# A change to a kernel

A Trainium2 kernel in raw Bass. Each change is traced through the code before it is run; then its result is given, and at the end why.

## The inputs

From the reference program:

~~~python
kernel_name = 'mk_gps_d1_gnn_r32_8f5331'
~~~

The reference program's inputs, by name, type and shape:

~~~text
x: float32 [3125, 256]
src: int32 [53125]
dst: int32 [53125]
L0_gnn_W_qkv: float32 [256, 768]
L0_gnn_b_qkv: float32 [768]
L0_gnn_W_out: float32 [512, 256]
L0_gnn_b_out: float32 [256]
L0_mix_Wq: float32 [256, 256]
L0_mix_bq: float32 [256]
L0_mix_Wk: float32 [256, 256]
L0_mix_bk: float32 [256]
L0_mix_Wv: float32 [256, 256]
L0_mix_bv: float32 [256]
L0_mix_Wfc: float32 [256, 256]
L0_mix_bfc: float32 [256]
L0_ffn_gate_w: float32 [256, 8]
L0_ffn_gate_b: float32 [8]
L0_ffn_w1: float32 [8, 256, 1024]
L0_ffn_b1: float32 [8, 1024]
L0_ffn_w2: float32 [8, 1024, 256]
L0_ffn_b2: float32 [8, 256]
~~~

## The kernel

This version passes the check below. Parts that the changes do not touch are left out, as marked.

~~~python
from contextlib import ExitStack
import concourse.bass as bass
from concourse import mybir
F32 = mybir.dt.float32
F32R = mybir.dt.float32r
BF16 = mybir.dt.bfloat16
I32 = mybir.dt.int32
ALU = mybir.AluOpType
ACT = mybir.ActivationFunctionType
AX = mybir.AxisListType
P = 128
LN_EPS = 1e-5
BIG = 1e30
NAN_TO_NUM = 10000.0
PACK_BITS = 12
# ... lines 16 to 19 left out
CH = 16
# ... lines 21 to 23 left out
class Shapes:
    def __init__(self, x, src, gate_w, w1):
        self.N, self.D = x.shape
# ... lines 27 to 30 left out
        self.DH = self.D // self.H
        self.KD = self.D // P
        self.FT = self.F // P
        self.NB = ceil_div(self.N, P)
        self.NT = self.N - (self.NB - 1) * P
        self.NP = self.NB + self.NB % 2
        self.TE = ceil_div(self.E, P)
        self.TG = ceil_div(self.TE, P)
        self.STEPS = self.TE + self.NB - 1
        self.CJ = ceil_div(self.STEPS, CH)
        self.SPAD = CH * self.CJ
        self.CAP = max(1, -(-5 * self.N // (4 * self.X)))
        assert self.STEPS % U == 0 and self.E % P and self.N < 1 << PACK_BITS
# ... lines 44 to 50 left out
    def __init__(self, eng, sem, start=0):
        self.eng, self.sem, self.n = eng, sem, start
# ... lines 53 to 58 left out
def gps_layer(nc, x, src, dst, W_qkv, b_qkv, W_out, b_out, Wq, bq, Wk, bk, Wv, bv, Wfc, bfc,
# ... lines 60 to 62 left out
    with top:
# ... lines 64 to 68 left out
        t = {
            "ident": keep("ident", [P, P]),
            "ident16": keep("ident16", [P, P], BF16),
# ... lines 72 to 90 left out
            t["wvT"] = sb("wvT", [P, z.KD, z.D])
            t["wfcT"] = sb("wfcT", [P, z.KD, z.D])
            t["wq"] = sb("wq", [P, z.KD, z.D])
            t["wo_x"] = sb("wo_x", [P, z.KD, z.D])
            t["mix_rows"] = sb("mix_rows", [1, 4, z.D])
            t["bq_wide"] = sb("bq_wide", [P, z.KD, P])
            t["blockmask"] = sb("blockmask", [P, P])
            t["gram"] = sb("gram", [P, z.KD, z.D + 1])
            with ExitStack() as qs:
                sb, _, _ = allocators(nc, qs)
                t["wqkv"] = sb("wqkv", [P, z.KD, 3 * z.D])
                t["bqkv"] = sb("bqkv", [P, 3 * z.D])
                t["q3"] = sb("q3", [P, z.NP * 3 * z.D], BF16)
                project_stage(nc, z, t, x, src, dst, W_qkv, b_qkv, W_out, b_out, Wq, bq, Wk, bk, Wv, bv,
                              Wfc, bfc, k_tab)
                score_stage(nc, z, t, k_tab, v_tab, x_buf)
            sb, _, sem = allocators(nc, first)
            t["v_in"] = sb("v_in", [P, U, z.D])
            t["index_v"] = sb("index_v", [P, U], I32)
            t["v_landed"] = [sem(f"v_landed{r}") for r in range(U // 2)]
            softmax_stage(nc, z, t, v_tab)
            t["acc"] = sb("acc", [P, z.NP + 1, z.D + z.H])
            message_stage(nc, z, t, v_tab)
            sublayer_stage(nc, z, t)
        expert_stage(nc, z, t, gate_w, gate_b, w1, b1, w2, b2, x_buf, y_buf, out)
def project_stage(nc, z, t, x, src, dst, W_qkv, b_qkv, W_out, b_out, Wq, bq, Wk, bk, Wv, bv, Wfc, bfc,
                  k_tab):
    N, D, H, KD, NB, NP, NT, E = z.N, z.D, z.H, z.KD, z.NB, z.NP, z.NT, z.E
    W3 = 3 * D // 2
    W2 = 2 * D // 2
    TW = z.TG * P
    LEFT = NP
    FULL, TAIL = E // P, E % P
    XPARTS = 4
    XT = ceil_div(NB - 1, XPARTS)
    with ExitStack() as st:
        sb, ps, sem = allocators(nc, st)
        xt = t["x1"]
        stats = sb("stats", [P, NP + 1, 6])
        mv = sb("mv", [P, NP + 1, 2])
        rstd = sb("rstd", [P, NP + 1])
        var_eps = sb("var_eps", [P, NP + 1])
        minus_half = sb("minus_half", [P, NP + 1])
        xn = sb("xn", [P, 2, D + 2])
        xnT_now = sb("xnT_now", [P, 2, KD, P])
        wqkv, bqkv = t["wqkv"], t["bqkv"]
        qf = sb("qf", [P, 2, D])
        q_rest = sb("q_rest", [P, 2, D])
        k_out_sb = sb("k_out_sb", [P, 2, D])
        zrow = sb("zrow", [1, 512])
        dst_rows = sb("dst_rows", [P, z.TG, P], I32)
        src_rows = sb("src_rows", [P, z.TG, P], I32)
        dst_rows_f = sb("dst_rows_f", [P, z.TG, P])
        pack_rows = sb("pack_rows", [P, z.TG, P])
        dstT = sb("dstT", [P, TW])
        packT = sb("packT", [P, TW])
        pack_diff = sb("pack_diff", [P, LEFT + TW])
        below = sb("below", [P, 2, z.TE])
        count = sb("count", [P, NP])
        count_i = sb("count_i", [P, NP], I32)
        count_t = sb("count_t", [P, NP], I32)
        first_step = sb("first_step", [P, NP])
        first_diag = sb("first_diag", [P, NP])
        first_col = sb("first_col", [P, 1])
        started = sb("started", [P, z.SPAD])
        step_no = sb("step_no", [P, z.SPAD])
        moved = sb("moved", [P, z.SPAD])
        pack_step = sb("pack_step", [P, z.SPAD])
        pack_i = sb("pack_i", [P, z.SPAD], I32)
        dst_i = sb("dst_i", [P, z.SPAD], I32)
        dst_f = sb("dst_f", [P, z.SPAD])
        win_f = sb("win_f", [P, z.SPAD])
        inside = sb("inside", [P, z.SPAD])
        wk = sb("wk", [P, KD, D])
        wv = sb("wv", [P, KD, D])
        wfc = sb("wfc", [P, KD, D])
        bq_col = sb("bq_col", [P, KD])
        gram = t["gram"]
        ps_T = ps("ps_T", [P, 2, 512])
        ps_G = ps("ps_G", [P, KD, 512])
# ... lines 171 to 177 stand in the diff
        gram_done, qkv_done, qkv_free = sem("gram_done"), sem("qkv_done"), sem("qkv_free")
        q_out, k_out = sem("q_out"), sem("k_out")
        q_split = sem("q_split")
        k_sent = [sem("k_sent0"), sem("k_sent1")]
        k_free = sem("k_free")
        tab, tab_rows, tab_turned, tab_counted = sem("tab"), sem("tab_rows"), sem("tab_turned"), sem("tab_counted")
        tab_started = sem("tab_started")
        w_turned, w_copied, gram_out = sem("w_turned"), sem("w_copied"), sem("gram_out")
# ... lines 186 to 195 stand in the diff
                pool.iota(t["lane"][:, :], [[1, P]], base=0, channel_multiplier=0,
# ... lines 197 to 216 stand in the diff
                                   base=0, pattern=[[-H, CH]], channel_multiplier=1).then_inc(selectors, 1)
                pool.wait_ge(selectors, 2)
                pool.affine_select(out=t["csel"][:, :], in_=t["csel"][:, :], compare_op=ALU.is_ge, fill=0.0,
                                   base=H - 1, pattern=[[H, CH]], channel_multiplier=-1).then_inc(selectors, 1)
                pool.memset(t["hsel"][:, :], 0.0).then_inc(selectors, 1)
                for c in range(CH):
                    pool.wait_ge(selectors, 4 + c)
                    pool.affine_select(out=t["hsel"][:, :], in_=t["hsel"][:, :], compare_op=ALU.not_equal,
                                       fill=1.0, base=-H * c, pattern=[[-1, H]],
                                       channel_multiplier=1).then_inc(selectors, 1)
                pool.wait_ge(ln, 2 * NP + 2)
                pool.tensor_scalar(var_eps[:, :], mv[:, :, 1], LN_EPS, None, ALU.add).then_inc(rooted, 1)
                pool.memset(minus_half[:, :], -0.5).then_inc(rooted, 1)
                pool.wait_ge(rooted, 2)
                pool.tensor_tensor(rstd[:, :], var_eps[:, :], minus_half[:, :], ALU.pow).then_inc(ln, 1)
                pool.sem_inc(q_split, 4)
                with pool.Fori(0, NP // 2) as i:
                    for j in range(2):
                        part = [t["q3"][:, bass.ds(i * (2 * 3 * D) + (3 * j + m) * D, D)] for m in range(3)]
                        pool.wait_ge(q_out, i * 4 + (2 * j + 2))
                        pool.sem_inc(passed, 1)
                        pool.tensor_tensor(q_rest[:, j, :], qf[:, j, :], part[0], ALU.subtract).then_inc(q_split, 1)
                        pool.wait_ge(q_split, i * 6 + (3 * j + 5))
                        pool.tensor_copy(part[1], q_rest[:, j, :]).then_inc(q_split, 1)
                        pool.wait_ge(q_split, i * 6 + (3 * j + 6))
                        pool.sem_inc(passed, 1)
# ... lines 243 to 254 stand in the diff
                        .then_inc(edges_in, 16)
                    sp.dma_start(rows_i[0:FULL - G * P, G, :],
# ... lines 257 to 262 stand in the diff
                        sp.dma_start(k_tab[bass.ds(i * (2 * P) + j * P, P), :], k_out_sb[:, j, :])\
                            .then_inc(k_sent[j], 16)
                        sp.wait_ge(k_sent[j], i * 16 + 16)
                        sp.sem_inc(k_free, 1)
            @block.scalar
            def _(act):
                act.dma_start(wqkv[:, :, :], W_qkv.rearrange("(k p) n -> p k n", p=P)).then_inc(w_in, 16)
                act.dma_start(bqkv[:, :], b_qkv.partition_broadcast(P)).then_inc(w_in, 16)
                for w_sb, w in ((wk, Wk), (wv, Wv), (wfc, Wfc), (t["wq"], Wq), (t["wo_x"], W_out[0:D, :]),
                                (t["wo_msg"], W_out[D:2 * D, :])):
                    act.dma_start(w_sb[:, :, :], w.rearrange("(k p) n -> p k n", p=P)).then_inc(mix_in, 16)
                for r, row in enumerate((bk, bv, bfc, b_out)):
                    act.dma_start(t["mix_rows"][:, r, :], row.rearrange("(a n) -> a n", a=1)).then_inc(mix_in, 16)
                with nc.allow_non_contiguous_dma(reason="256 numbers, one per partition"):
                    act.dma_start(bq_col[:, :], bq.rearrange("(k p) -> p k", p=P)).then_inc(mix_in, 16)
                def copy_turned(tile, slot):
                    act.wait_ge(turned, tile + 1)
                    act.activation(xnT_now[:, slot, :, :], ps_T[:, slot, 0:KD * P].rearrange("p (k c) -> p k c", k=KD),
                                   ACT.Copy).then_inc(xnT_ready, 1)
                    act.activation(t["xnT"][:, :, bass.ds(tile * P, P)],
# ... lines 283 to 289 stand in the diff
                        .then_inc(w_copied, 1)
# ... lines 291 to 296 stand in the diff
                        act.wait_ge(qkv_done, tile + 1)
# ... lines 298 to 320 stand in the diff
                dve.scalar_tensor_tensor(out=pack_rows[:, :, :], in0=src_rows[:, :, :], scalar=float(1 << PACK_BITS),
                                         in1=dst_rows[:, :, :], op0=ALU.mult, op1=ALU.add).then_inc(tab_rows, 1)
                dve.wait_ge(tab_turned, 1)
# ... lines 324 to 329 stand in the diff
                    if b % 2 == 0:
                        c.settle()
# ... lines 332 to 337 stand in the diff
                c.add(dve.tensor_scalar(count_t[:, :], count_i[:, :], 7, None, ALU.logical_shift_right))
                c.settle()
                c.add(dve.tensor_copy(count[:, :], count_t[:, :]))
                c.settle()
                c.add(dve.scalar_tensor_tensor(out=first_step[:, :], in0=count[:, :], scalar=1.0,
                                               in1=t["lane"][:, 0:NP], op0=ALU.add, op1=ALU.add))
                c.settle()
                c.add(dve.memset(first_step[:, NB - 1:NP], 1e6))
                c.settle()
                c.add(dve.tensor_tensor(first_diag[:, :], first_step[:, :], t["ident"][:, 0:NP], ALU.mult))
                c.settle()
                c.add(dve.tensor_reduce(first_col[:, :], first_diag[:, :], AX.X, ALU.add))
                c.settle()
                dve.tensor_scalar(started[:, :], step_no[:, :], first_col[:, :], None, ALU.is_ge).then_inc(tab_started, 1)
                dve.wait_ge(tab_counted, 2)
                c.add(dve.tensor_copy(win_f[:, :], ps_qkv[:, 1, 0, 0:z.SPAD]))
                c.settle()
                dve.sem_inc(k_free, 2)
                dve.sem_inc(qkv_free, 3)
                base = c.n
                dve.wait_ge(w_in, 32)
                with dve.Fori(0, NP // 2) as i:
                    for j in range(2):
                        tile = i * 2 + j
                        dve.wait_ge(gram_done, tile + 1)
                        normalise(tile + 1, (j + 1) % 2)
                        dve.scalar_tensor_tensor(out=moved[:, :], in0=step_no[:, :],
                                                 scalar=first_step[:, bass.ds(tile, 1)],
                                                 in1=pack_diff[:, bass.ds(LEFT - 1 - tile, z.SPAD)],
                                                 op0=ALU.is_ge, op1=ALU.mult).then_inc(tab, 1)
                        dve.wait_ge(tab, i * 4 + (base + 2 * j + 1))
                        dve.tensor_tensor(pack_step[:, :], pack_step[:, :], moved[:, :], ALU.add).then_inc(tab, 1)
                        dve.wait_ge(qkv_done, tile + 2)
                        dve.wait_ge(q_split, i * 6 + (3 * j + 1))
                        dve.wait_ge(k_free, tile + 1)
                        q16 = t["q3"][:, bass.ds(i * (2 * 3 * D) + 3 * j * D, D)]
                        for part, o, signal in ((0, qf[:, j, :], q_out), (0, q16, q_out),
                                                (1, k_out_sb[:, j, :], k_out)):
                            cols = slice(part * z.DH, (part + 1) * z.DH)
                            dve.tensor_tensor(
                                o.rearrange("p (a h c) -> p a h c", a=2, c=z.DH),
                                ps_qkv[:, j, :, 0:W2].rearrange("p a (h c) -> p a h c", c=2 * z.DH)[:, :, :, cols],
                                bqkv[:, :].rearrange("p (a h c) -> p a h c", a=2, c=3 * z.DH)[:, :, :, cols],
                                ALU.add).then_inc(signal, 1)
                        dve.wait_ge(k_out, tile + 1)
                        dve.sem_inc(qkv_free, 1)
                        dve.wait_ge(tab, i * 4 + (base + 2 * j + 2))
                c = Chain(dve, tab, base + 2 * NP)
                c.add(dve.tensor_copy(pack_i[:, :], pack_step[:, :]))
                c.settle()
                c.add(dve.tensor_scalar(t["src_step"][:, 0:z.SPAD], pack_i[:, :], PACK_BITS, None, ALU.logical_shift_right))
                c.add(dve.tensor_scalar(dst_i[:, :], pack_i[:, :], (1 << PACK_BITS) - 1, None, ALU.bitwise_and))
                c.add(dve.tensor_copy(t["window"][:, :], win_f[0:1, :]))
                c.settle()
                c.add(dve.tensor_copy(dst_f[:, :], dst_i[:, :]))
                c.settle()
                c.add(dve.scalar_tensor_tensor(out=t["dst_rel"][:, :], in0=win_f[:, :], scalar=-float(P),
                                               in1=dst_f[:, :], op0=ALU.mult, op1=ALU.add))
                c.settle()
                c.add(dve.tensor_scalar(inside[:, :], t["dst_rel"][:, :], 0.0, None, ALU.is_ge))
                c.settle()
                c.add(dve.scalar_tensor_tensor(out=inside[:, :], in0=t["dst_rel"][:, :], scalar=float(P),
                                               in1=inside[:, :], op0=ALU.is_lt, op1=ALU.mult))
                c.settle()
                c.add(dve.scalar_tensor_tensor(out=moved[:, :], in0=dst_f[:, :], scalar=1.0,
                                               in1=inside[:, :], op0=ALU.add, op1=ALU.mult))
                c.settle()
                c.add(dve.tensor_scalar(t["key"][:, :], moved[:, :], -1.0, None, ALU.add))
                dve.wait_ge(gram_done, NP + 2)
                dve.tensor_copy(gram[:, :, :], ps_G[:, :, 0:D + 1]).then_inc(gram_out, 1)
            @block.tensor
            def _(pe):
                def turn(tile, slot):
                    pe.wait_ge(xn_ready, tile + 1)
                    for k in range(KD):
                        last = pe.transpose(ps_T[:, slot, k * P:(k + 1) * P], xn[:, slot, k * P:(k + 1) * P],
                                            t["ident"][:, :])
# ... lines 415 to 422 stand in the diff
                        last = pe.transpose(ps_qkv[:, 0, r, g * P:(g + 1) * P], edge_rows[:, g, :], t["ident"][:, :])
                last.then_inc(tab_turned, 1)
                pe.wait_ge(mix_in, 16 * 11)
                for n, w_sb in enumerate((wk, wv, wfc)):
                    if n:
                        pe.wait_ge(w_copied, n)
                    for ki in range(KD):
                        for ko in range(KD):
# ... lines 431 to 437 stand in the diff
                pe.wait_ge(tab_started, 1)
                pe.matmul(ps_qkv[:, 1, 0, 0:z.SPAD], t["ones"][0:NP, :], started[0:NP, :], start=True, stop=True)\
                    .then_inc(tab_counted, 1)
# ... lines 441 to 446 stand in the diff
                        tile = i * 2 + j
                        for k in range(KD):
                            last = pe.matmul(ps_G[:, k, 0:D + 2], xn[:, j, k * P:(k + 1) * P], xn[:, j, :],
                                             start=False, stop=False, skip_group_check=True)
                        last.then_inc(gram_done, 1)
                        pe.wait_ge(xnT_ready, tile * 2 + 2)
                        pe.wait_ge(qkv_free, tile + 2)
                        for a in range(2):
                            for k in range(KD):
                                qk_cols = wqkv[:, k, a * W3:(a + 1) * W3].rearrange(
                                    "p (h c) -> p h c", c=3 * z.DH)[:, :, 0:2 * z.DH]
                                last = pe.matmul(ps_qkv[:, j, a, 0:W2].rearrange("p (h c) -> p h c", c=2 * z.DH),
                                                 xnT_now[:, j, k, :], qk_cols, start=(k == 0), stop=(k == KD - 1))
                            if a == 0:
                                turn(tile + 1, (j + 1) % 2)
                        last.then_inc(qkv_done, 1)
                for k in range(KD):
                    last = pe.matmul(ps_G[:, k, 0:D + 2], zrow[:, 0:P], zrow[:, 0:D + 2], start=False, stop=True,
                                     skip_group_check=True)
                last.then_inc(gram_done, 1)
def score_stage(nc, z, t, k_tab, v_tab, x_buf):
    D, H, KD, NP, STEPS = z.D, z.H, z.KD, z.NP, z.STEPS
    HALF = U // 2
    loops = ((0, NP // 2, True), (NP // 2, STEPS // U - NP // 2, False))
    assert NP // 2 < STEPS // U
    with ExitStack() as st:
        sb, ps, sem = allocators(nc, st)
        k_in = sb("k_in", [P, KRING, D])
        index = sb("index", [P, U], I32)
        hot = sb("hot", [P, HOTS, P], BF16)
        hotT = sb("hotT", [P, 4, P], BF16)
        prod = sb("prod", [P, 4, D])
        zeros = sb("zeros", [P, CAP_ROWS // P * D])
        xT_v = sb("xT_v", [P, KD, P])
        v_out = sb("v_out", [P, D])
        ps_hot = ps("ps_hot", [P, 4, 1024], BF16)
        ps_q = ps("ps_q", [P, 4, D])
        ps_v = ps("ps_v", [P, 512])
        k_landed = [sem(f"k_landed{r}") for r in range(KRING // 2)]
        staged, hot_ready, hot_turned, hotT_ready = (sem("staged"), sem("hot_ready"), sem("hot_turned"),
                                                     sem("hotT_ready"))
        passed = sem("passed_k")
        q_ready, dot_done, score_done = sem("q_ready"), sem("dot_done"), sem("score_done")
        zeroed, padded, tail_zero = sem("zeroed"), sem("padded"), sem("tail_zero")
        x_copied, v_done, v_ready, v_sent, v_free = (sem("x_copied"), sem("v_done"), sem("v_ready"), sem("v_sent"),
                                                     sem("v_free"))
        with nc.Block() as block:
            @block.sync
            def _(sp):
                sp.wait_ge(zeroed, 1)
                for e in range(z.X):
                    sp.dma_start(x_buf[e * CAP_ROWS:(e + 1) * CAP_ROWS, :].rearrange("(p r) d -> p (r d)", p=P),
                                 zeros[:, :]).then_inc(padded, 16)
                sp.wait_ge(padded, 16 * z.X)
                sp.sem_inc(v_free, 1)
                with sp.Fori(0, NP) as i:
                    sp.wait_ge(v_ready, i + 2)
                    sp.dma_start(v_tab[bass.ds(i * P, P), :], v_out[:, :]).then_inc(v_sent, 16)
                    sp.wait_ge(v_sent, i * 16 + 16)
                    sp.sem_inc(v_free, 1)
            @block.gpsimd
            def _(pool):
                pool.memset(zeros[:, :], 0.0).then_inc(zeroed, 1)
                with pool.Fori(0, STEPS // U) as i:
                    for j in range(U):
                        r = j % KRING
                        if r == 0:
                            pool.wait_ge(staged, i * 2 + (j // KRING + 1))
                        pool.wait_ge(dot_done, i * U + (j + 1))
                        pool.sem_inc(passed, 1)
                        pool.indirect_dma_start(k_in[:, r, :], None, k_tab,
                                                bass.IndirectOffsetOnAxis(ap=index[:, j:j + 1], axis=0))\
                            .then_inc(k_landed[r // 2], 16)
            @block.scalar
            def _(act):
                for first, count, with_v in loops:
                    at = first * U
                    with act.Fori(0, count) as i:
                        for j in range(U):
                            if with_v and j % HALF == 0:
# ... lines 527 to 534 left out
            def _(dve):
# ... lines 536 to 549 left out
                for first, count, with_v in loops:
                    at = first * U
                    with dve.Fori(0, count) as i:
                        for j in range(0, U, 2):
# ... lines 554 to 567 left out
                            if with_v and j % HALF == HALF // 4 * 4:
# ... lines 569 to 571 left out
                                dve.tensor_tensor(v_out[:, :].rearrange("p (h c) -> p h c", h=H),
                                                  ps_v[:, 0:D].rearrange("p (h c) -> p h c", h=H),
                                                  t["bqkv"][:, :].rearrange("p (h c) -> p h c", h=H)[:, :, 2 * z.DH:],
                                                  ALU.add).then_inc(v_ready, 1)
            @block.tensor
            def _(pe):
                def turn(s, j):
                    pe.wait_ge(hot_ready, s + 1)
                    pe.transpose(ps_hot[:, j % 4, 0:P], hot[:, j % HOTS, :], t["ident16"][:, :]).then_inc(hot_turned, 1)
                pe.sem_inc(v_done, 1)
                turn(0, 0)
                turn(1, 1)
                for first, count, with_v in loops:
                    at = first * U
                    with pe.Fori(0, count) as i:
                        node_tile = load_windows(pe, t["window"], i, z.NB - 1, at)
                        for j in range(U):
                            turn(i * U + (at + j + 2), (j + 2) % U)
# ... lines 590 to 596 left out
                            if with_v and j % HALF == 3:
# ... lines 598 to 600 left out
                                for k in range(KD):
                                    v_cols = t["wqkv"][:, k, :].rearrange("p (h c) -> p h c", h=H)[:, :, 2 * z.DH:]
# ... lines 603 to 609 left out
def softmax_stage(nc, z, t, v_tab):
    H, CJ, SPAD, D, KD, N = z.H, z.CJ, z.SPAD, z.D, z.KD, z.N
# ... lines 612 to 614 left out
    COEF = 1.0 / z.DH ** 0.5
    assert CJ % GJ == 0
    with ExitStack() as st:
        sb, ps, sem = allocators(nc, st)
# ... lines 619 to 621 left out
        S = sb("S", [P, L])
# ... lines 623 to 655 left out
        with nc.Block() as block:
            @block.gpsimd
            def _(pool):
                pool.memset(count_one[:, :], float(N)).then_inc(mix_const, 1)
# ... lines 660 to 668 left out
            def _(pe):
                pe.wait_ge(key_done, 1)
                for n in range(2 * NG):
# ... lines 672 to 676 left out
                    for m in range(GJ):
                        last = pe.transpose(ps_in[:, n % 4, m * P:(m + 1) * P],
                                            cols[:, (n % NG) * GJ + m, :], t["ident"][:, :])
                    last.then_inc(turned_in, 1)
                pe.transpose(ps_small[0:H, 0, 0:P], t["hsel"][:, :], t["ident"][:, :]).then_inc(pe_small, 1)
                pe.wait_ge(mix_const, 1)
                for k in range(KD):
                    pe.transpose(ps_mix[0:1, 0, k * P:(k + 1) * P], gram[:, k, D:D + 1], t["ident"][:, :])
# ... lines 685 to 715 left out
                for i in range(KD):
# ... lines 717 to 719 left out
                    last = pe.matmul(ps_mix[:, i, 0:D], t["ident"][:, :], t["wo_x"][:, i, :], start=False, stop=True)
# ... lines 721 to 727 left out
                for g in range(NG):
# ... lines 729 to 731 left out
                    for m in range(GJ):
                        j = g * GJ + m
                        last = pe.transpose(ps_in[:, g % 4, m * P:(m + 1) * P], fwd[:, j * P:(j + 1) * P],
                                            t["ident"][:, :])
# ... lines 736 to 763 left out
            def _(dve):
# ... lines 765 to 773 left out
                c.add(dve.tensor_tensor(starts[:, 1:L], keyT[:, 1:L], keyT[:, 0:L - 1], ALU.not_equal))
# ... lines 775 to 798 left out
                c.add(dve.tensor_tensor(seam[:, 1:CH], row[:, 0, 1:CH], row[:, 1, 0:CH - 1], ALU.not_equal))
# ... lines 800 to 816 left out
                c.add(dve.tensor_scalar(bwd[:, :], keyT[:, :], ends[:, 0:1], -BIG, ALU.not_equal, ALU.mult))
                c.add(dve.tensor_scalar(pen[:, 0:L], keyT[:, :], ends[:, 1:2], -BIG, ALU.not_equal, ALU.mult))
# ... lines 819 to 844 left out
def message_stage(nc, z, t, v_tab):
    D, H = z.D, z.H
# ... lines 847 to 849 left out
    with ExitStack() as st:
        sb, ps, sem = allocators(nc, st)
# ... lines 852 to 860 left out
        with nc.Block() as block:
# ... lines 862 to 900 left out
            def _(dve):
                def weight(s, r, slot):
                    dve.tensor_tensor(weighted[:, slot:slot + 2, 0:D].rearrange("p a (h c) -> p a h c", h=H),
                                      v_in[:, r:r + 2, :].rearrange("p a (h c) -> p a h c", h=H),
                                      t["scores"][:, bass.ds(s, 2), :].unsqueeze(3)
                                      .to_broadcast([P, 2, H, z.DH]), ALU.mult).then_inc(v_used, 2)
# ... lines 907 to 912 left out
                with dve.Fori(0, z.STEPS // U) as i:
                    node_tile = load_windows(dve, t["window"], i, z.NB - 1)
# ... lines 915 to 940 left out
def sublayer_stage(nc, z, t):
    D, H, KD, NB, NP, NT, N = z.D, z.H, z.KD, z.NB, z.NP, z.NT, z.N
    with ExitStack() as st:
        sb, ps, sem = allocators(nc, st)
# ... lines 945 to 949 left out
        part = sb("part", [P, 2, D])
# ... lines 951 to 956 left out
        with nc.Block() as block:
            @block.scalar
            def _(act):
                def copy_turned(tile, slot):
                    act.wait_ge(turned, tile + 1)
                    act.activation(msgT[:, slot, :, :], ps_T[:, slot, 0:KD * P].rearrange("p (k c) -> p k c", k=KD),
                                   ACT.Copy).then_inc(copied, 1)
                    act.activation(xT_now[:, slot, :, :], t["xnT"][:, :, bass.ds(tile * P, P)],
                                   ACT.Copy).then_inc(copied, 1)
                with act.Fori(0, NP // 2) as i:
                    for j in range(2):
                        copy_turned(i * 2 + j, j)
            @block.vector
            def _(dve):
# ... lines 971 to 973 left out
                def finish(i, j):
                    tile = i * 2 + j
                    dve.wait_ge(out_done, tile + 1)
                    dve.tensor_tensor(part[:, j, :], ps_o[:, j, 0:D], t["out_bias"][:, :], ALU.add).then_inc(evac, 1)
                    dve.wait_ge(evac, i * 4 + (2 * j + 5))
                    rows = t["x1"][:, bass.ds(tile, 1), :]
                    dve.tensor_tensor(rows, rows, part[:, j, :].unsqueeze(1), ALU.add).then_inc(evac, 1)
                    dve.wait_ge(evac, i * 4 + (2 * j + 6))
                    dve.sem_inc(passed, 1)
                    dve.bn_stats(t["stats2"][:, bass.ds(tile, 1), :], rows).then_inc(ln2, 1)
# ... lines 984 to 988 left out
            def _(pool):
                def message(tile, slot):
                    pool.tensor_tensor(msg[:, slot, :].rearrange("p (h c) -> p h c", h=H),
                                       t["acc"][:, bass.ds(tile, 1), 0:D].rearrange("p a (h c) -> p (a h) c", h=H),
                                       rden[:, bass.ds(tile, 1), :].rearrange("p a h -> p (a h)").unsqueeze(2)
                                       .to_broadcast([P, H, z.DH]), ALU.mult).then_inc(msg_ready, 1)
# ... lines 995 to 1004 left out
            def _(pe):
                def turn(tile, slot):
                    pe.wait_ge(msg_ready, tile + 1)
                    for k in range(KD):
                        last = pe.transpose(ps_T[:, slot, k * P:(k + 1) * P], msg[:, slot, k * P:(k + 1) * P],
                                            t["ident"][:, :])
                    last.then_inc(turned, 1)
                def tile_sum(i, j, more):
# ... lines 1013 to 1018 left out
                    if more:
                        turn(tile + 1, (j + 1) % 2)
# ... lines 1021 to 1024 left out
                turn(0, 0)
# ... lines 1026 to 1030 left out
def expert_stage(nc, z, t, gate_w, gate_b, w1, b1, w2, b2, x_buf, y_buf, out):
    N, D, KD, NB, NP, NT, X, F, FT, CAP = z.N, z.D, z.KD, z.NB, z.NP, z.NT, z.X, z.F, z.FT, z.CAP
    CT = CAP_ROWS // P
    YT = 4
    groups = [(a, min(a + YT, NB)) for a in range(0, NB, YT)]
    CAPE = CAP + CAP % 2
    FAR = 1 << 20
    with ExitStack() as st:
        sb, ps, sem = allocators(nc, st)
        h = sb("h", [P, NP, D])
        hT = sb("hT", [P, 2, 2 * KD, P])
        mv = sb("mv2", [P, NP, 2])
# ... lines 1043 to 1113 left out
        with nc.Block() as block:
            @block.sync
            def _(sp):
# ... lines 1117 to 1143 left out
                sp.wait_ge(scattered, 16 * NB)
# ... lines 1145 to 1164 left out
                for g, (a, b) in enumerate(groups):
                    b = min(b, NB - 1)
# ... lines 1167 to 1170 left out
                sp.dma_start(out[(NB - 1) * P:N, :], t["x1"][0:NT, NB - 1, :]).then_inc(out_sent, 16)
                sp.wait_ge(out_sent, 16 * (ceil_div(NB - 1, YT) + 1))
            @block.gpsimd
            def _(pool):
                pool.memset(minus_half[:, :], -0.5).then_inc(rooted, 1)
                pool.wait_ge(ln2, NP)
                pool.tensor_scalar(var_eps[:, :], mv[:, :, 1], LN_EPS, None, ALU.add).then_inc(rooted, 1)
# ... lines 1178 to 1183 left out
                pool.iota(lane_less[:, :], [[1, X]], base=-X, channel_multiplier=0,
                          allow_small_or_imprecise_dtypes=True).then_inc(ready, 1)
                pool.iota(dropped[:, :], [[P, NP]], base=-N, channel_multiplier=1,
                          allow_small_or_imprecise_dtypes=True).then_inc(ready, 1)
                pool.wait_ge(ready, 6)
                pool.affine_select(out=upper16[:, :], in_=upper16[:, :], compare_op=ALU.is_ge, fill=0.0,
                                   base=0, pattern=[[1, P]], channel_multiplier=-1).then_inc(ready, 1)
# ... lines 1191 to 1193 left out
                for n in range(NB):
# ... lines 1195 to 1207 left out
                pool.wait_ge(scattered, 16 * NB)
                for slot in range(2):
                    pool.wait_ge(y_sent[slot], 16 * (X // 2))
                for n in range(NB):
# ... lines 1212 to 1264 left out
            def _(dve):
                dve.sem_inc(y_ready, 1)
                for n in range(NP):
                    dve.bn_aggr(mv[:, n, :], t["stats2"][:, n, :]).then_inc(ln2, 1)
# ... lines 1269 to 1271 left out
                with dve.Fori(0, NP) as i:
                    dve.tensor_scalar(h[:, bass.ds(i, 1), :], t["x1"][:, bass.ds(i, 1), :], mv[:, bass.ds(i, 1), 0],
# ... lines 1274 to 1366 left out
            def _(pe):
                pe.wait_ge(small_in, 48)
                pe.transpose(ps_y[:, 0, 0:X * FT], b1_rows[:, :], t["ident"][0:X * FT, 0:X * FT]).then_inc(b1_turned, 1)
                def turn(pair):
                    for m in range(2):
                        pe.wait_ge(h_ready, pair * 2 + m + 1)
                        for k in range(KD):
                            last = pe.transpose(ps_T[:, pair % 2, (m * KD + k) * P:(m * KD + k + 1) * P],
                                                h[:, pair * 2 + m, k * P:(k + 1) * P], t["ident"][:, :])
                    last.then_inc(turned, 1)
                turn(0)
                for pair in range(NP // 2):
                    if pair + 1 < NP // 2:
                        turn(pair + 1)
# ... lines 1381 to 1393 left out
                def turn_rows(i, j):
                    pe.wait_ge(xb_in[j], i * 16 + 16)
                    for k in range(KD):
                        for q in range(CT):
                            last = pe.transpose(ps_T[:, k, q * P:(q + 1) * P],
                                                xb[:, j, q, k * P:(k + 1) * P], t["ident"][:, :])
# ... lines 1400 to 1451 left out
~~~

## The check

Each version is built for the chip and then run in the instruction-level simulator with its race detector on. The run must end, and the outputs must be finite and agree with the reference within bounds. A version can fail by a data race, a semaphore race, a deadlock, NaN or inf, wrong values, a read of memory that it has not written, or a refusal by the build. The simulator fills memory that was never written with NaN and refuses most reads of bytes that still belong to an earlier tile. The race detector takes semaphore waits and drains, with what follows from them, as order. Queue order serves between TensorE's matmuls and transposes, except in the row-tile case below; on another engine it does not order a compute instruction's write after an earlier compute instruction's read, whatever the distance. It also counts as data races, when nothing orders them, two engines on one PSUM bank and 32-partition quadrant, reads included; two matmuls from different row tiles of one tiling mode into one bank and quadrant; and two Pool instructions in which different Q7 cores both read or both write the same 16 partitions, the cores being counted from each operand's start partition. A wait on an engine's compute instruction covers its earlier compute instructions. Most reads of SBUF or PSUM bytes last written under another tensor's name are refused, padding included.

## Change 1, to the kernel above

~~~diff
--- before.py
+++ after.py
@@ -171,7 +171,7 @@
         ps_qkv = ps("ps_qkv", [P, 2, 2, 512])
         rooted = sem("rooted")
         passed = sem("passed")
-        cleared, consts, selectors = sem("cleared"), sem("consts"), sem("selectors")
+        cleared, eyes, consts, selectors = sem("cleared"), sem("eyes"), sem("consts"), sem("selectors")
         x_in = [sem(f"x_in{part}") for part in range(XPARTS + 1)]
         w_in, mix_in, edges_in = sem("w_in"), sem("mix_in"), sem("edges_in")
         ln, xn_ready, turned, xnT_ready = sem("ln"), sem("xn_ready"), sem("turned"), sem("xnT_ready")
@@ -186,10 +186,17 @@
         with nc.Block() as block:
             @block.gpsimd
             def _(pool):
+                pool.memset(src_rows[:, :, :], 0).then_inc(cleared, 1)
+                pool.memset(dst_rows[:, :, :], (1 << PACK_BITS) - 1).then_inc(cleared, 1)
+                pool.memset(count[:, :], 0.0).then_inc(cleared, 1)
+                for eye in (t["ident"], t["ident16"]):
+                    pool.memset(eye[:, :], 0.0).then_inc(eyes, 1)
+                pool.wait_ge(eyes, 2)
+                for eye in (t["ident"], t["ident16"]):
+                    pool.affine_select(out=eye[:, :], in_=eye[:, :], compare_op=ALU.not_equal, fill=1.0,
+                                       base=0, pattern=[[-1, P]], channel_multiplier=1).then_inc(eyes, 1)
                 pool.memset(xt[:, NB - 1:NP + 1, :], 0.0).then_inc(cleared, 1)
-                pool.memset(src_rows[:, :, :], 0).then_inc(cleared, 1)
                 pool.memset(t["src_step"][:, z.SPAD:], 0).then_inc(cleared, 1)
-                pool.memset(dst_rows[:, :, :], (1 << PACK_BITS) - 1).then_inc(cleared, 1)
                 pool.memset(xn[:, :, D:D + 2], 1.0).then_inc(consts, 1)
                 pool.memset(t["ones"][:, :], 1.0).then_inc(consts, 1)
                 pool.memset(zrow[:, :], 0.0).then_inc(consts, 1)
@@ -197,20 +204,13 @@
                           allow_small_or_imprecise_dtypes=True).then_inc(consts, 1)
                 pool.iota(step_no[:, :], [[1, z.SPAD]], base=0, channel_multiplier=0,
                           allow_small_or_imprecise_dtypes=True).then_inc(consts, 1)
-                pool.memset(t["ident"][:, :], 0.0).then_inc(consts, 1)
-                pool.memset(t["ident16"][:, :], 0.0).then_inc(consts, 1)
                 pool.memset(t["blockmask"][:, :], 0.0).then_inc(consts, 1)
                 pool.memset(pack_diff[:, 0:LEFT], 0.0).then_inc(consts, 1)
-                pool.memset(count[:, :], 0.0).then_inc(consts, 1)
-                pool.wait_ge(consts, 10)
-                for eye in (t["ident"], t["ident16"]):
-                    pool.affine_select(out=eye[:, :], in_=eye[:, :], compare_op=ALU.not_equal, fill=1.0,
-                                       base=0, pattern=[[-1, P]], channel_multiplier=1).then_inc(consts, 1)
                 for g in range(P // z.DH):
                     a = g * z.DH
-                    pool.wait_ge(consts, 12 + g)
+                    pool.wait_ge(consts, 7 + g)
                     pool.memset(t["blockmask"][a:a + z.DH, a:a + z.DH], 1.0 / N).then_inc(consts, 1)
-                pool.wait_ge(consts, 12 + P // z.DH)
+                pool.wait_ge(consts, 7 + P // z.DH)
                 pool.memset(t["csel"][:, :], 1.0).then_inc(selectors, 1)
                 pool.wait_ge(selectors, 1)
                 pool.affine_select(out=t["csel"][:, :], in_=t["csel"][:, :], compare_op=ALU.is_ge, fill=0.0,
@@ -243,12 +243,7 @@
                         pool.tensor_tensor(part[2], q_rest[:, j, :], part[1], ALU.subtract).then_inc(q_split, 1)
             @block.sync
             def _(sp):
-                for part in range(XPARTS):
-                    a, b = part * XT, min((part + 1) * XT, NB - 1)
-                    sp.dma_start(xt[:, a:b, :], x[a * P:b * P, :].rearrange("(t p) d -> p t d", p=P))\
-                        .then_inc(x_in[part], 16)
-                sp.wait_ge(cleared, 4)
-                sp.dma_start(xt[0:NT, NB - 1, :], x[(NB - 1) * P:N, :]).then_inc(x_in[XPARTS], 16)
+                sp.wait_ge(cleared, 2)
                 for rows_i, edges in ((dst_rows, dst), (src_rows, src)):
                     G = FULL // P
                     sp.dma_start(rows_i[:, 0:G, :], edges[0:G * P * P].rearrange("(g p e) -> p g e", g=G, e=P))\
@@ -257,6 +252,12 @@
                                  edges[G * P * P:FULL * P].rearrange("(p e) -> p e", e=P)).then_inc(edges_in, 16)
                     sp.dma_start(rows_i[FULL - G * P:FULL - G * P + 1, G, 0:TAIL],
                                  edges[FULL * P:E].rearrange("(p e) -> p e", e=TAIL)).then_inc(edges_in, 16)
+                for part in range(XPARTS):
+                    a, b = part * XT, min((part + 1) * XT, NB - 1)
+                    sp.dma_start(xt[:, a:b, :], x[a * P:b * P, :].rearrange("(t p) d -> p t d", p=P))\
+                        .then_inc(x_in[part], 16)
+                sp.wait_ge(cleared, 5)
+                sp.dma_start(xt[0:NT, NB - 1, :], x[(NB - 1) * P:N, :]).then_inc(x_in[XPARTS], 16)
                 with sp.Fori(0, NP // 2) as i:
                     for j in range(2):
                         sp.wait_ge(k_out, i * 2 + j + 1)
@@ -283,7 +284,6 @@
                                    ps_T[:, slot, 0:KD * P].rearrange("p (k c) -> p k c", k=KD),
                                    ACT.Copy).then_inc(xnT_ready, 1)
                 act.sem_inc(xnT_ready, 1)
-                copy_turned(0, 0)
                 for n, w_t in enumerate((t["wkT"], t["wvT"], t["wfcT"])):
                     act.wait_ge(w_turned, n + 1)
                     act.activation(w_t[:, :, :].rearrange("p k n -> p (k n)"), ps_qkv[:, 1, 1, :], ACT.Copy)\
@@ -291,6 +291,7 @@
                 for k in range(KD):
                     act.activation(t["bq_wide"][:, k, :], t["ones"][:, :], ACT.Copy, scale=bq_col[:, k:k + 1])\
                         .then_inc(w_copied, 1)
+                copy_turned(0, 0)
                 with act.Fori(0, NP // 2) as i:
                     for j in range(2):
                         tile = i * 2 + j
@@ -298,23 +299,9 @@
                         copy_turned(tile + 1, (j + 1) % 2)
             @block.vector
             def _(dve):
-                for i in range(NP + 1):
-                    if i % XT == 0 and i < NB - 1:
-                        dve.wait_ge(x_in[i // XT], 16)
-                    if i == NB - 1:
-                        dve.wait_ge(x_in[XPARTS], 16)
-                        dve.wait_ge(cleared, 1)
-                    dve.bn_stats(stats[:, i, :], xt[:, i, :]).then_inc(ln, 1)
-                dve.wait_ge(ln, NP + 1)
-                for i in range(NP + 1):
-                    dve.bn_aggr(mv[:, i, :], stats[:, i, :]).then_inc(ln, 1)
-                dve.wait_ge(ln, 2 * NP + 2)
-                dve.wait_ge(ln, 2 * NP + 3)
-                dve.wait_ge(consts, 12 + P // z.DH)
                 def normalise(tile, slot):
                     dve.tensor_scalar(xn[:, slot, 0:D], xt[:, bass.ds(tile, 1), :], mv[:, bass.ds(tile, 1), 0],
                                       rstd[:, bass.ds(tile, 1)], ALU.subtract, ALU.mult).then_inc(xn_ready, 1)
-                normalise(0, 0)
                 c = Chain(dve, tab)
                 dve.wait_ge(edges_in, 96)
                 c.add(dve.tensor_copy(dst_rows_f[:, :, :], dst_rows[:, :, :]))
@@ -324,6 +311,18 @@
                 c.add(dve.tensor_copy(dstT[:, :], ps_qkv[:, 0, 0, 0:TW]))
                 c.add(dve.tensor_copy(packT[:, :], ps_qkv[:, 0, 1, 0:TW]))
                 c.settle()
+                for i in range(NP + 1):
+                    if i % XT == 0 and i < NB - 1:
+                        dve.wait_ge(x_in[i // XT], 16)
+                    if i == NB - 1:
+                        dve.wait_ge(x_in[XPARTS], 16)
+                        dve.wait_ge(cleared, 4)
+                    dve.bn_stats(stats[:, i, :], xt[:, i, :]).then_inc(ln, 1)
+                dve.wait_ge(ln, NP + 1)
+                for i in range(NP + 1):
+                    dve.bn_aggr(mv[:, i, :], stats[:, i, :]).then_inc(ln, 1)
+                dve.wait_ge(ln, 2 * NP + 2)
+                dve.wait_ge(cleared, 3)
                 for b in range(1, NB):
                     c.add(dve.tensor_scalar(below[:, b % 2, :], dstT[:, 0:z.TE], float(P * b), None, ALU.is_lt,
                                             ALU.add, accum_out=count[:, b - 1:b]))
@@ -332,6 +331,9 @@
                 c.add(dve.tensor_tensor(pack_diff[:, LEFT:LEFT + TW - 1], packT[:, 0:TW - 1], packT[:, 1:TW],
                                         ALU.subtract))
                 c.add(dve.tensor_copy(pack_step[:, :], packT[:, 0:z.SPAD]))
+                dve.wait_ge(consts, 7 + P // z.DH)
+                dve.wait_ge(ln, 2 * NP + 3)
+                normalise(0, 0)
                 dve.wait_ge(tab_counted, 1)
                 c.add(dve.tensor_copy(count_i[:, :], ps_qkv[:, 1, 0, 0:NP]))
                 c.settle()
@@ -415,8 +417,7 @@
                     last.then_inc(turned, 1)
                 pe.sem_inc(qkv_done, 1)
                 pe.sem_inc(gram_done, 1)
-                pe.wait_ge(consts, 12 + P // z.DH)
-                turn(0, 0)
+                pe.wait_ge(eyes, 4)
                 pe.wait_ge(tab_rows, 1)
                 for r, edge_rows in enumerate((dst_rows_f, pack_rows)):
                     for g in range(z.TG):
@@ -431,7 +432,7 @@
                             last = pe.transpose(ps_qkv[:, 1, 1, ki * D + ko * P:ki * D + (ko + 1) * P],
                                                 w_sb[:, ko, ki * P:(ki + 1) * P], t["ident"][:, :])
                     last.then_inc(w_turned, 1)
-                pe.wait_ge(w_copied, 3)
+                pe.wait_ge(consts, 7 + P // z.DH)
                 pe.wait_ge(tab, 3 + NB - 1)
                 pe.matmul(ps_qkv[:, 1, 0, 0:NP], t["ones"][:, :], count[:, :], start=True, stop=True)\
                     .then_inc(tab_counted, 1)
@@ -441,6 +442,8 @@
                 for k in range(KD):
                     pe.matmul(ps_G[:, k, 0:D + 2], zrow[:, 0:P], zrow[:, 0:D + 2], start=True, stop=False,
                               skip_group_check=True)
+                turn(0, 0)
+                pe.wait_ge(w_copied, 3)
                 pe.wait_ge(w_in, 32)
                 with pe.Fori(0, NP // 2) as i:
                     for j in range(2):
~~~

### Trace

1. The diff, hunk by hunk.
 - Semaphores: a new `eyes` is added.
 - Pool head: `src_rows`, `dst_rows`, `count` now count on `cleared` as 1, 2, 3. Both eyes are zeroed and selected on `eyes` (1 to 4). Then come `xt` (`cleared` 4) and `src_step` (5), followed by `xn` columns, `ones` and `zrow` on `consts`.
 - Pool constants: the eye and `count` instructions leave `consts`, and the base changes from 12 to 7.
 - SP: edge loads go first after `cleared` 2; the x loads follow, and the tail load follows `cleared` 5.
 - ACT: `copy_turned(0, 0)` moves behind the three `w_t` copies and the `bq_wide` activations.
 - DVE: statistics move behind the edge-row work; the `consts` wait, the `ln` wait and `normalise(0, 0)` move behind `pack_step`.
 - PE: the `consts` wait gives way to `pe.wait_ge(eyes, 4)`; `turn(0, 0)` and `pe.wait_ge(w_copied, 3)` move after the `ps_G` zeroing; a `consts` wait stands where `w_copied` 3 stood.

2. Pool counts. `consts`: `xn` 1, `ones` 2, `zrow` 3, lane 4, `step_no` 5, `blockmask` 6, `pack_diff` 7. The first block memset waits for 7, so the zeroing of `blockmask` is complete. Block g waits for 7 + g and raises to 8 + g; the last reaches 7 + P // DH, which is the value awaited afterwards. The constants agree. `eyes`: two memsets give 2, the wait for 2 precedes both in-place selects, and these raise it to 4. PE waits for 4, so `ident` is finished before its first transpose.

3. `cleared` against its readers. Edge DMAs overwrite `src_rows` and `dst_rows`, whose memsets are 1 and 2: `sp.wait_ge(cleared, 2)` closes that. The tail load overwrites `xt[0:NT, NB - 1]`, memset at 4; SP waits for 5. DVE reads the padded tiles after `cleared` 4 and after `x_in[XPARTS]`. The accumulations into `count` come after `dve.wait_ge(cleared, 3)`. `edges_in` gets 2 x 3 DMAs x 16 = 96, matching `dve.wait_ge(edges_in, 96)`.

4. DVE's sequence. `dst_rows_f` takes `tab` to 1, `pack_rows` raises `tab_rows`; after `tab_turned` the copies of `dstT` and `packT` bring `tab` to 3. The bn loop and aggregates raise `ln` to 2(NP + 1) = 2NP + 2, which Pool awaits before making `rstd` and raising it to 2NP + 3. Does anything before the moved `consts` wait need a Pool constant? The `below` loop needs `count`, covered. `pack_diff[:, LEFT:...]` is disjoint from the memset `0:LEFT`. `step_no`, `lane` and `ident` are read only after `dve.wait_ge(consts, 7 + P // z.DH)`. DVE is sound.

5. Could the shuffled waits form a cycle? PE needs `tab_rows`, then `mix_in` 16 * 11 (six weights, four rows, one column), then w copies from ACT, then `consts`, then `tab` at 3 + NB - 1. DVE reaches that count from the `below` loop, needing only x loads and Pool. DVE next waits for `ln` 2NP + 3, which Pool supplies, normalises tile 0, and waits for `tab_counted` 1. PE supplies it, receives `tab_started`, gives `tab_counted` 2, zeroes `ps_G` and turns tile 0, whose `xn_ready` 1 was already raised. ACT at `copy_turned(0, 0)` then gets `turned` 1. No cycle is present.

6. PSUM banks. With `ps_qkv` as [P, 2, 2, 512] fp32, each last index pair is one 2 KiB bank. Weight transposes and ACT's copies use bank (1, 1); the count matmuls use (1, 0). PE may now write (1, 0) while ACT still reads (1, 1), which are different banks. The loop's tile 1 write into (1, 1) follows `pe.wait_ge(w_copied, 3)`. The Trainium skill says two engines collide per bank and quadrant, so separate banks are safe. `zrow` is read by PE after the new `consts` wait.

7. The ACT move takes away a wait. Formerly ACT's first compute wait was `turned` 1, raised by PE after `pe.wait_ge(consts, 12 + P // z.DH)`, so everything ACT did later was ordered behind all Pool constants. Now ACT runs `act.wait_ge(w_turned, n + 1)` for n = 0, 1, 2, the three copies, and then `act.activation(t["bq_wide"][:, k, :], t["ones"][:, :], ACT.Copy, scale=bq_col[:, k:k + 1])`. Who orders the Pool write `pool.memset(t["ones"][:, :], 1.0).then_inc(consts, 1)` before this read?

8. Following `w_turned` 3 backwards. PE raised it after `eyes` 4, `tab_rows` 1, `mix_in` 176, and `w_copied` 1 and 2. `eyes` 4 covers Pool only up to the second select; `ones` is memset later, after `xt`, `src_step` and `xn`. `tab_rows` covers DVE's `dst_rows_f` and `pack_rows`, behind `edges_in` 96. Those DMAs were issued after `cleared` 2, earlier still in Pool's stream. `mix_in` comes from ACT's own DMAs, which wait for nothing. `w_copied` is ACT itself. PE's `consts` wait stands after the last `w_turned` increment, and DVE's stands after `tab_rows`. None of the routes reaches `consts` 2.

9. Does `bq_col` share the fault? Its load is among the 11 `mix_in` DMAs, so `w_turned` covers it. Only `ones` is exposed. Pool will probably have written it long before, as the weights must first arrive, so the data read are likely 1.0 and the values right. The detector, however, takes only waits and drains, with what follows from them, as order between two engines, and ACT's read against Pool's write has none. Both k = 0 and k = KD - 1 read it before ACT's next wait, `turned` 1.

10. Weighing. Counters, bank use, DVE's dependencies and progress hold. The one fault is the unordered pair on `ones`, Pool memset against ACT `bq_wide`, present on every schedule because no semaphore path joins them. A read of an unwritten `ones` would need Pool to lag the weight loads and is much less likely than the race report. The forecast is a data race.

Verdict before the run: it fails with a data race (chance of passing: 4 in 100).

### Result

The version failed with a data race.

~~~text
RaceCondition: Single-core race (core 0)
READ(ones) without proper synchronization with prior op WRITE(ones) which is Pool instruction #16, but this READ is only synchronized with Pool instructions through #12.
Prior Instruction I-67 :  PL Memset out=[dt.float32@ones_set:[[128, 128], [1, 128]]] mode=Const constant=1065353216  update:S[consts]++1
Current Instruction I-307 : ACT Activation out=[dt.float32@bq_wide_set:[[256, 128], [1, 128]]] in=[dt.float32@ones_set:[[128, 128], [1, 128]], 0, dt.float32@bq_col_set:[[2, 128], [1, 1]], 0] func=ActivationFunctionType.Copy  update:S[w_copied]++1
~~~

## Trying a fix

Steps 7 to 9 found it. The WRITE is Pool instruction #16, the `ones` memset that raises `consts` to 2; the READ is ACT's `bq_wide` activation, synchronised only through #12. Four instructions earlier stands the second eye select, the reach of `eyes` 4. ACT needs its own `consts` wait.

~~~diff
--- before.py
+++ after.py
@@ -289,4 +289,5 @@
                     act.activation(w_t[:, :, :].rearrange("p k n -> p (k n)"), ps_qkv[:, 1, 1, :], ACT.Copy)\
                         .then_inc(w_copied, 1)
+                act.wait_ge(consts, 7 + P // z.DH)
                 for k in range(KD):
                     act.activation(t["bq_wide"][:, k, :], t["ones"][:, :], ACT.Copy, scale=bq_col[:, k:k + 1])\
~~~

The wait asks for the full `consts` total, 7 + P // DH, so it covers the `ones` memset and leaves no uncounted increment. Pool reaches that total without waiting for ACT, DVE or PE, so no cycle arises. The three `w_t` copies stay ahead of the wait, as does the early edge work. What remains is a second fault hidden by the first; the other moved readers and banks show none. Chance of passing: 90 in 100.

The patched version passed the check.

The run confirms the missing order at `ones`; the patched version was not run on a chip. The patch cures the fault but orders more than needed. `consts` 2 already covers `ones`, whereas the full total also holds `bq_wide` behind `zrow`, the iotas, `pack_diff` and `blockmask`. ACT's work from `copy_turned(0, 0)` on gains no new order by that: `turned` 1 already follows PE's full `consts` wait.

## Why change 1 failed

The check sets the rule: a read on one engine needs an order from the write on another, made by semaphore waits or drains and what follows from them. In the passing kernel PE executed `pe.wait_ge(consts, 12 + P // z.DH)` before the weight transposes, so `w_turned`, as well as `turned`, carried the order to ACT.

The Trainium skill's architecture overview calls unsynchronised access between engines a real hazard. On a chip, stale `ones` would spoil `bq_wide`, although Pool probably finishes long before the weights arrive (not run).

The trace in hindsight. The forecast was right, and by the reported pair. Step 8 decided it, by following `w_turned` back to `eyes` 4 and finding no route to `consts` 2. Step 7 is incomplete: it credits the old order to `turned` alone, while `w_turned` carried it too, since PE's old `consts` wait also preceded the weight transposes. Moving `copy_turned(0, 0)` alone would therefore have left `ones` ordered; PE's wait had to change as well. The patched version passes with the rest of the change in place, which agrees with the count, cycle and bank findings of steps 2 to 6 in the simulator. Step 9's view that the data would probably be 1.0 remains a guess for a chip; no run there shows it.

To carry over. When a wait on one engine is narrowed or moved later, list the reads and writes that got their order through it, on that engine and, through its later increments, on others, and trace each back to the earlier accesses that it must follow.
